# Cleanup of the schedule constants and planner, with per-tile loading of the first input chunk and per-tile storing of the last output chunk

A Trainium2 kernel in raw Bass, reviewed for correctness before it was run.

## The reference

~~~python
import numpy as np
import jax
import jax.numpy as jnp
def _softmax(x, axis=-1):
    return jax.nn.softmax(x, axis=axis)
def _gelu(x):
    return jax.nn.gelu(x, approximate=True)
def _silu(x):
    return jax.nn.silu(x)
def _sigmoid(x):
    return jax.nn.sigmoid(x)
def _layernorm(x, axis=-1, eps=1e-05):
    m = jnp.mean(x, axis=axis, keepdims=True)
    v = jnp.var(x, axis=axis, keepdims=True)
    return (x - m) / jnp.sqrt(v + eps)
def _scatter_add(tgt, idx, src, axis=0):
    return tgt.at[idx].add(src)
def _segment_sum(src, seg, n):
    return jax.ops.segment_sum(src, seg, n)
kernel_name = 'mk_macaron_d1_jaxref_r8_21c69f'
def setup_inputs(seed: int=0):
    np.random.seed(seed)
    _w = jnp.asarray
    def _L0_attn_setup():
        import jax, jax.numpy as jnp
        import numpy as np
        HIDDEN = 256
        HEADS = 16
        HEAD_DIM = HIDDEN // HEADS
        key = jax.random.key(seed)
        kx, kq, kk, kv, ko = jax.random.split(key, 5)
        s = 1.0 / np.sqrt(HIDDEN)
        return {'x': jax.random.normal(kx, (2, 256, HIDDEN), dtype=jnp.float32), 'Wq': jax.random.normal(kq, (HIDDEN, HIDDEN), dtype=jnp.float32) * s, 'Wk': jax.random.normal(kk, (HIDDEN, HIDDEN), dtype=jnp.float32) * s, 'Wv': jax.random.normal(kv, (HIDDEN, HIDDEN), dtype=jnp.float32) * s, 'Wo': jax.random.normal(ko, (HIDDEN, HIDDEN), dtype=jnp.float32) * s}
    _L0_attn_in = _L0_attn_setup()
    def _L0_ffn_setup():
        import jax, jax.numpy as jnp
        import numpy as np
        HID = 256
        INTER = 1024
        NEXP = 8
        TOPK = 2
        EPS = 1e-05
        def _mock_fused_moe(x, selected_experts, routing_weights, expert_weight):
            y = jnp.einsum('bsh,hd->bsd', x, expert_weight)
            scale = routing_weights.sum(axis=-1, keepdims=True)
            return y * scale
        key = jax.random.key(seed)
        ks = jax.random.split(key, 6)
        s = lambda fan_in: 1.0 / np.sqrt(fan_in)
        return {'hidden_states': jax.random.normal(ks[0], (4, 512, HID), dtype=jnp.float32), 'gate_w': jax.random.uniform(ks[1], (HID, NEXP), jnp.float32, -s(HID), s(HID)), 'up_w': jax.random.uniform(ks[2], (HID, INTER), jnp.float32, -s(HID), s(HID)), 'down_w': jax.random.uniform(ks[3], (INTER, HID), jnp.float32, -s(INTER), s(INTER)), 'expert_weight': jax.random.normal(ks[4], (HID, HID), dtype=jnp.float32), 'ln_gamma': jnp.ones((HID,), jnp.float32), 'ln_beta': jnp.zeros((HID,), jnp.float32)}
    _L0_ffn_in = _L0_ffn_setup()
    _d = {'L0_attn_x': _L0_attn_in['x'], 'L0_attn_Wq': _L0_attn_in['Wq'], 'L0_attn_Wk': _L0_attn_in['Wk'], 'L0_attn_Wv': _L0_attn_in['Wv'], 'L0_attn_Wo': _L0_attn_in['Wo'], 'L0_ffn_gate_w': _L0_ffn_in['gate_w'], 'L0_ffn_up_w': _L0_ffn_in['up_w'], 'L0_ffn_down_w': _L0_ffn_in['down_w'], 'L0_ffn_expert_weight': _L0_ffn_in['expert_weight'], 'L0_ffn_ln_gamma': _L0_ffn_in['ln_gamma'], 'L0_ffn_ln_beta': _L0_ffn_in['ln_beta']}
    _x0 = _d['L0_attn_x']
    _d['L0_attn_x'] = jax.random.normal(jax.random.fold_in(jax.random.key(seed), 1), (1, 2048, 256), dtype=_x0.dtype)
    del _x0
    return _d
def reference(L0_attn_x, L0_attn_Wq, L0_attn_Wk, L0_attn_Wv, L0_attn_Wo, L0_ffn_gate_w, L0_ffn_up_w, L0_ffn_down_w, L0_ffn_expert_weight, L0_ffn_ln_gamma, L0_ffn_ln_beta):
    def _L0_attn_ref(x, Wq, Wk, Wv, Wo):
        import jax, jax.numpy as jnp
        import numpy as np
        HIDDEN = 256
        HEADS = 16
        HEAD_DIM = HIDDEN // HEADS
        b, s, _ = x.shape
        def split_heads(t):
            return t.reshape(b, s, HEADS, HEAD_DIM).transpose(0, 2, 1, 3)
        Q = split_heads(x @ Wq.T)
        K = split_heads(x @ Wk.T)
        V = split_heads(x @ Wv.T)
        scores = jnp.einsum('bhqd,bhkd->bhqk', Q, K) / jnp.sqrt(jnp.float32(HEAD_DIM))
        causal = jnp.tril(jnp.ones((s, s), dtype=bool))
        scores = jnp.where(causal, scores, jnp.float32(-jnp.inf))
        attn = jax.nn.softmax(scores, axis=-1)
        out = jnp.einsum('bhqk,bhkd->bhqd', attn, V)
        out = out.transpose(0, 2, 1, 3).reshape(b, s, HIDDEN)
        return out @ Wo.T
    def _L0_ffn_ref(hidden_states, gate_w, up_w, down_w, expert_weight, ln_gamma, ln_beta):
        import jax, jax.numpy as jnp
        import numpy as np
        HID = 256
        INTER = 1024
        NEXP = 8
        TOPK = 2
        EPS = 1e-05
        def _mock_fused_moe(x, selected_experts, routing_weights, expert_weight):
            y = jnp.einsum('bsh,hd->bsd', x, expert_weight)
            scale = routing_weights.sum(axis=-1, keepdims=True)
            return y * scale
        residuals = hidden_states
        logits = jnp.einsum('bsh,he->bse', hidden_states, gate_w)
        routing_weights, selected_experts = jax.lax.top_k(logits, TOPK)
        h = jnp.einsum('bsh,hi->bsi', residuals, up_w)
        h = jnp.square(jax.nn.relu(h))
        shared_out = jnp.einsum('bsi,ih->bsh', h, down_w)
        moe_out = _mock_fused_moe(hidden_states, selected_experts, routing_weights, expert_weight)
        y = shared_out + moe_out
        mu = y.mean(axis=-1, keepdims=True)
        var = jnp.mean(jnp.square(y - mu), axis=-1, keepdims=True)
        return (y - mu) * jax.lax.rsqrt(var + EPS) * ln_gamma + ln_beta
    x = L0_attn_x
    x = x + 0.5 * _L0_ffn_ref(_layernorm(x, axis=-1), L0_ffn_gate_w, L0_ffn_up_w, L0_ffn_down_w, L0_ffn_expert_weight, L0_ffn_ln_gamma, L0_ffn_ln_beta)
    x = x + _L0_attn_ref(_layernorm(x, axis=-1), L0_attn_Wq, L0_attn_Wk, L0_attn_Wv, L0_attn_Wo)
    x = x + 0.5 * _L0_ffn_ref(_layernorm(x, axis=-1), L0_ffn_gate_w, L0_ffn_up_w, L0_ffn_down_w, L0_ffn_expert_weight, L0_ffn_ln_gamma, L0_ffn_ln_beta)
    return x
_drawn_inputs = setup_inputs
def setup_inputs(seed=0):
    import zlib
    import numpy as np
    out = dict(_drawn_inputs(seed))
    spreads = {'L0_ffn_ln_gamma': (1.0, 0.2), 'L0_ffn_ln_beta': (0.0, 0.1)}
    factors = {}
    for name, (base, spread) in spreads.items():
        noise = np.random.default_rng([zlib.crc32(name.encode()), seed]).standard_normal(out[name].shape)
        drawn = base * np.exp(spread * noise) if base else spread * noise
        out[name] = jnp.asarray(drawn.astype(out[name].dtype))
    for name, factor in factors.items():
        out[name] = (out[name] * factor).astype(out[name].dtype)
    return out
~~~

## The kernel before

This version passed the check below.

Parts that the change does not touch are left out, as marked.

~~~python
from contextlib import ExitStack
import concourse.bass as bass
from concourse import mybir
F32 = mybir.dt.float32
F32R = mybir.dt.float32r
BF16 = mybir.dt.bfloat16
ALU = mybir.AluOpType
ACT = mybir.ActivationFunctionType
AX = mybir.AxisListType
P = 128
S = 2048
D = 256
I = 1024
E = 8
H = 16
DH = D // H
KC = D // P
IC = I // P
CH = 512
NC = S // CH
TC = CH // P
NT = S // P
IH = I // 2
G = 4
NG = H // G
YW = D + E
PARTS = 6 * DH
NSH = 3
EPS = 1e-5
LOWEST = -3.0e38
SCALE = float(DH) ** -0.5
KB = 1024
PJ = (2, 3, 6, 7)
STACK0 = 1
IN_C2 = 1
TURN_W = 2
SEL_AT = 1
TURNING = 2
SENDING = 7
PROJ_AT = 7
PROJ_PER = 1
DIAG_COST = 300
PRO = 16
NB = 4
UNITS = [(c, g) for c in range(NC) for g in range(NG)]
NU = len(UNITS)
STEPS = [(u, kt) for u, (c, g) in enumerate(UNITS) for kt in range(TC * c + TC)]
FIRST = [sum(TC * c + TC for c, _ in UNITS[:u]) for u in range(NU + 1)]
PIECES = [(u, i, ch, pair) for u, (c, g) in enumerate(UNITS) for i in range(TC) for ch in range(c + 1) for pair in range(2)]
NR = 2
WARM = 32
TURN_X = 1
LAG = 2
LEAD = 5
STATS_AT = 2
TURN_AFTER = 1
LAST_PROJ = 2
def attention_plan():
    plan, done = [], [0]
    later, turning, sending = {}, {}, {}
    def width(s):
        u, kt = STEPS[s]
        return CH - max(0, P * (kt - TC * UNITS[u][0]))
    step_cost = [G * (2 * width(s) + 60) for s in range(len(STEPS))]
    piece_cost = []
    for u, i, ch, pair in PIECES:
        piece_cost.append(2 * CH + 60 if ch < UNITS[u][0] else 2 * P * (i + 1) + DIAG_COST)
    def at(step, *event):
        later.setdefault(step, []).append(event)
    def turns():
        for w in list(turning):
            turning[w] -= 1
            if turning[w] <= 0 or done[0] == len(PIECES):
                plan.append(("turn", w))
                del turning[w]
                sending[w] = SENDING
    def piece():
        u = PIECES[done[0]][0]
        plan.append(("max", done[0]))
        done[0] += 1
        turns()
        if done[0] == len(PIECES) or PIECES[done[0]][0] != u:
            plan.append(("top", u))
            turning[u] = TURNING
    def tick(force=False):
        if done[0] == len(PIECES):
            turns()
        for w in list(sending):
            sending[w] -= 1
            if not sending[w] or force:
                plan.append(("rows", w))
                del sending[w]
    for u, (c, g) in enumerate(UNITS):
        at(FIRST[u + 1] + LAG + 2, "inv", u)
        if g % 2:
            at(FIRST[u + 1] + LAG + 5, "norm", u)
        if g == NG - 1 and c < NC - 1:
            for k in range(TC):
                at(FIRST[u + 1] + LAG + PROJ_AT + k // PROJ_PER, "proj", (c, k))
    while done[0] < PRO:
        piece()
    tick(True)
    for s, (u, kt) in enumerate(STEPS):
        start, end = FIRST[u], FIRST[u + 1]
        if kt == 0:
            goal = min(len(PIECES), 2 * (FIRST[min(u + 2, NU)] + LEAD)) if u + 1 < NU else len(PIECES)
            ahead = sum(piece_cost[done[0]:goal])
            total = sum(step_cost[start:end - (LEAD if u == NU - 2 else 0)])
            spent = 0
            given = 0
        for j in range(G):
            plan.append(("exp", (s, j)))
            tick()
            if j == 2 and s >= LAG:
                plan.append(("pv", s - LAG))
                if STEPS[s - LAG + 1][0] != STEPS[s - LAG][0]:
                    acc = STEPS[s - LAG][0]
            spent += step_cost[s] / G
            if j == 3 and s >= LAG and STEPS[s - LAG + 1][0] != STEPS[s - LAG][0]:
                plan.append(("acc", STEPS[s - LAG][0]))
            while done[0] < goal and given + piece_cost[done[0]] / 2 <= ahead * spent / total:
                given += piece_cost[done[0]]
                piece()
        if s == end - 1:
            while done[0] < goal:
                piece()
        plan.extend(later.pop(s, []))
        if s == FIRST[NU - 2]:
            plan.append(("norm_x", None))
    for s in range(len(STEPS) - LAG, len(STEPS)):
        if s == len(STEPS) - TURN_X:
            plan.append(("turn_x", None))
        plan.append(("pv", s))
    plan.append(("acc", NU - 1))
    for s in sorted(later):
        plan.extend(later[s])
    return plan
PLAN = attention_plan()
def slots_of(plan):
    uses = [e for e in plan if e[0] in ("max", "turn", "proj")]
    return {e: z for z, e in enumerate(uses)}
SLOT = slots_of(PLAN)
PROJECTED = [SLOT[("proj", (c, TC - 1))] + 1 for c in range(NC - 1)]
SLOTS = len(SLOT)
EARLY = IN_C2 + 2 * TC
EARLY_EVENTS = [[]]
for n_events, planned in enumerate(PLAN):
    EARLY_EVENTS[-1].append(planned)
    if planned in SLOT:
        if len(EARLY_EVENTS) == EARLY:
            break
        EARLY_EVENTS.append([])
MAIN = n_events + 1
def bank_of(z):
    return 0 if z < EARLY else 4 + 2 * (z % 2)
LAST_PIECE = [max(n for n, p in enumerate(PIECES) if p[0] == u) for u in range(NU)]
def build(nc, x_in, wqT, wkT, wvT, woT, gate_w, up_w, down_w, expert_w, gamma, beta, out):
    def at(name, kb, shape, dt):
        return nc.alloc_sbuf_tensor_at(name, shape, dt, offset=16512 + int(kb * KB))
    with ExitStack() as ctx:
        def sem(name):
            return ctx.enter_context(nc.semaphore(name))
# ... lines 163 to 168 left out
        def tiny(name, shape, dt=F32):
# ... lines 170 to 174 left out
            small += -(-size // 32) * 32
            return t
        eps_t = tiny("eps_t", [P, 1])
        stat = tiny("stat", [P, TC, 6])
# ... lines 179 to 189 left out
        WU, WD, WG = KC * I, IC * D, KC * YW
        wall = at("wall", 8, [P, 2 * (WU + WD + WG)], F32R)
        wu = [wall[:, k * WU:(k + 1) * WU].rearrange("p (c n) -> p c n", c=KC) for k in range(2)]
        o = 2 * WU
        wd = [wall[:, o + k * WD:o + (k + 1) * WD].rearrange("p (c n) -> p c n", c=IC) for k in range(2)]
        o += 2 * WD
        wg = [wall[:, o + k * WG:o + (k + 1) * WG].rearrange("p (c n) -> p c n", c=KC) for k in range(2)]
        x = at("x", 52.125, [P, NT, D], F32)
        xn = at("xn", 44.125, [P, 2, TC, D], F32)
        xT = [[at(f"xT{b}{k}", 68.5 + 8 * b + 4 * k, [P, KC, CH], F32R) for k in range(2)] for b in range(2)]
        hT = [at(f"hT{k}", 85 + 16 * k, [P, IC, CH], F32R) for k in range(2)]
        relu = at("relu", 117, [P, NR, CH], F32)
        sq = at("sq", 121, [P, 2, CH], F32)
        moe = at("moe", 125, [P, 2, D], F32)
        y = at("y", 127, [P, 2, D], F32)
        yh = at("yh", 129, [P, 2, D], F32)
        raw_u = at("raw_u", 133, [P, KC, I], F32)
        raw_d = at("raw_d", 141, [P, IC, D], F32)
        raw_g = at("raw_g", 149, [P, KC, YW], F32)
        wp = [[at(f"wp{m}{k}", 154 + 4 * m + 2 * k, [P, KC, D], F32R) for k in range(2)] for m in range(3)]
        xqT = [[at(f"xqT{b}{k}", 178 + 8 * b + 4 * k, [P, KC, CH], F32R) for k in range(2)] for b in range(2)]
        parts = at("parts", 166, [P, NB, 3, CH], BF16)
        rest = at("rest", 194, [P, 2, CH], F32)
        NRE = 2
        Q = at("Q", 8.125, [P, NC, H, CH], BF16)
        K = at("K", 72.125, [P, H, S], BF16)
        V = at("V", 136.125, [P, NT, H, DH + 1], F32)
        pr = at("pr", 154, [P, 3, G, CH], F32)
        sums = at("sums", 178, [P, 2, CH], F32)
        att = at("att", 182, [P, KC, CH], F32)
        rb = at("rb", 186, [P, 2, CH], F32)
        x1t = at("x1t", 190, [P, TC, D], F32)
        mrow = at("mrow", 194, [G * TC, 2, NSH, P], BF16)
        mrest = at("mrest", 195.5, [G * TC, 2, P], F32)
        den = at("den", 196.5, [P, 2, G * CH // P], F32)
        inv = at("inv", 197, [P, 2, G * CH // P], F32)
        raw_w = at("raw_w", 198, [P, 3, KC, D], F32)
        mxp = at("mxp", 204, [P, 3, NC + 1, G, TC], F32)
        neg = at("neg", 206.5, [G * TC, 2, P], F32)
        mcol = at("mcol", 205, [P, 2, G * TC], F32)
        ones = at("ones", 205.25, [NSH, CH], BF16)
        ps = ctx.enter_context(nc.psum_tensor("ps", [P, 8, CH], F32))
        wall_d = nc.dram_tensor("wall_d", (P, 2 * (WU + WD + WG)), F32).ap()
        x1_d = nc.dram_tensor("x1_d", (S, D), F32).ap()
        x2_d = nc.dram_tensor("x2_d", (S, D), F32).ap()
        part_d = nc.dram_tensor("part_d", (2, 3, D, S), BF16).ap()
        sums_d = nc.dram_tensor("sums_d", (NU, G, 32, CH), F32).ap()
        inv_d = nc.dram_tensor("inv_d", (NU, G * CH), F32).ap()
        def rows(ap, c):
            return ap[c * CH:(c + 1) * CH, :].rearrange("(t p) d -> p t d", p=P)
        x_loaded = [[sem(f"x_loaded{f}{c}") for c in range(NC)] for f in range(2)]
        wu_loaded, wv_loaded, wd_loaded, wg_loaded, wp_loaded, wo_loaded, gb_loaded = (sem(n) for n in ("wu_loaded", "wv_loaded", "wd_loaded", "wg_loaded", "wp_loaded", "wo_loaded", "gb_loaded"))
        consts_ready = sem("consts_ready")
        w_hi, w_lo = sem("w_hi"), sem("w_lo")
        wall_stored, wall_back = sem("wall_stored"), sem("wall_back")
        gb_ready = sem("gb_ready")
        eps_ready = sem("eps_ready")
        act_own = sem("act_own")
        dve = sem("dve")
        pool = sem("pool")
        stats_done, mv_ready, sd_ready, xn_ready = sem("stats_done"), sem("mv_ready"), sem("sd_ready"), sem("xn_ready")
        turned, xT_hi, xT_lo = sem("turned"), sem("xT_hi"), sem("xT_lo")
        up_done, relu_done, sq_done, hi_done, lo_done = (sem(n) for n in ("up_done", "relu_done", "sq_done", "hi_done", "lo_done"))
        moe_done, y_done = sem("moe_done"), sem("y_done")
        route_ready, moe_scaled, y_summed = sem("route_ready"), sem("moe_scaled"), sem("y_summed")
        mv2_ready, sd2_ready, yh_ready, x_beta, x_done = (sem(n) for n in ("mv2_ready", "sd2_ready", "yh_ready", "x_beta", "x_done"))
        x1_stored = [sem(f"x1_stored{c}") for c in range(NC)]
        x2_stored = [sem(f"x2_stored{c}") for c in range(NC)]
        out_stored = sem("out_stored")
        pj_done, part_h, rest_done, part_m, part_l = (sem(n) for n in ("pj_done", "part_h", "rest_done", "part_m", "part_l"))
        vj_done, v_done, v_ones = sem("vj_done"), sem("v_done"), sem("v_ones")
        parts_stored = [sem(f"parts_stored{k}") for k in range(NB)]
        qk_loaded = [sem(f"qk_loaded{c}") for c in range(NC)]
        ones_ready, ones_loaded = sem("ones_ready"), sem("ones_loaded")
        at_start = sem("at_start")
        slot_full, slot_free = sem("slot_full"), sem("slot_free")
        top_ready, mrow_ready = sem("top_ready"), sem("mrow_ready")
        m_loaded = [sem(f"m_loaded{k}") for k in range(2)]
        qk_done, exp_done, sel_done, pv_done, acc_out = (sem(n) for n in ("qk_done", "exp_done", "sel_done", "pv_done", "acc_out"))
        sums_stored, den_loaded, inv_ready, inv_stored, norm_done = (sem(n) for n in ("sums_stored", "den_loaded", "inv_ready", "inv_stored", "norm_done"))
        att_loaded = [sem(f"att_loaded{k}") for k in range(NG)]
        rb_loaded = [sem(f"rb_loaded{k}") for k in range(NG)]
        x1t_loaded = sem("x1t_loaded")
        NF = NC
        FT = NC * TC
        def turn_no(phase, c):
            return phase * NC + c
        def diag_before(s):
            return sum(1 for u, kt in STEPS[:s] if kt >= TC * UNITS[u][0])
        DIAG = [diag_before(s) for s in range(len(STEPS) + 1)]
        block = ctx.enter_context(nc.Block())
        @block.sync
        def _(sp):
            sp.dma_start(x[:, 0:TC, :], rows(x_in, 0)).then_inc(x_loaded[0][0], 16)
            for k, loaded in enumerate((wu_loaded, wv_loaded)):
                sp.dma_start(raw_u[:, :, k * IH:(k + 1) * IH], up_w.rearrange("(c p) n -> p c n", p=P)[:, :, k * IH:(k + 1) * IH]).then_inc(loaded, 16)
            sp.dma_start(raw_g[:, :, 0:D], expert_w.rearrange("(c p) n -> p c n", p=P)).then_inc(wg_loaded, 16)
            sp.dma_start(raw_g[:, :, D:YW], gate_w.rearrange("(c p) n -> p c n", p=P)).then_inc(wg_loaded, 16)
            sp.dma_start(raw_d[:], down_w.rearrange("(c p) n -> p c n", p=P)).then_inc(wd_loaded, 16)
            sp.dma_start(x[:, TC:2 * TC, :], rows(x_in, 1)).then_inc(x_loaded[0][1], 16)
            sp.dma_start(gam[:], gamma.rearrange("(a d) -> a d", a=1).broadcast_to([P, D])).then_inc(gb_loaded, 16)
            sp.dma_start(bet[:], beta.rearrange("(a d) -> a d", a=1).broadcast_to([P, D])).then_inc(gb_loaded, 16)
            for c in range(2, NC):
                sp.dma_start(x[:, TC * c:TC * c + TC, :], rows(x_in, c)).then_inc(x_loaded[0][c], 16)
            for m, w in enumerate((wqT, wkT, wvT)):
                sp.dma_start(raw_w[:, m], w.rearrange("(c p) n -> p c n", p=P)).then_inc(wp_loaded, 16)
            sp.dma_start(wo[:], woT.rearrange("(c p) n -> p c n", p=P)).then_inc(wo_loaded, 16)
            sp.wait_ge(w_hi, 4)
            sp.wait_ge(w_lo, 4)
            sp.dma_start(wall_d, wall[:].bitcast(F32)).then_inc(wall_stored, 16)
            for c in range(NC):
                sp.wait_ge(x_done, TC * (c + 1))
                sp.dma_start(rows(x1_d, c), x[:, TC * c:TC * c + TC, :]).then_inc(x1_stored[c], 16)
            sp.wait_ge(wall_stored, 16)
            sp.wait_ge(y_summed, FT)
            for c in range(NC):
                sp.wait_ge(x1_stored[c], 16)
            sp.wait_ge(ones_ready, 1)
            sp.dma_start(K[PARTS:PARTS + NSH].rearrange("r h (a s) -> r (h a) s", s=CH), ones[:].rearrange("r (a s) -> r a s", a=1).broadcast_to([NSH, H * NC, CH])).then_inc(ones_loaded, 16)
            def stack(c):
                for k in range(NB):
                    sp.wait_ge(parts_stored[k], 16 * (c + 1))
                if c == 2:
                    sp.wait_ge(turned, 2 * NC)
                for m, dst in ((0, Q[:, c]), (1, K[:, :, c * CH:(c + 1) * CH])):
                    row = 0
                    for part in range(3):
                        src = part_d[m, :, :, c * CH:(c + 1) * CH]
                        if m == 0:
                            src = src[part:part + 1].broadcast_to([3 - part, D, CH])
                        else:
                            src = src[0:3 - part].rearrange("a (d h) s -> (a d) h s", d=DH)
                        sp.dma_start(dst[row:row + (3 - part) * DH], src).then_inc(qk_loaded[c], 16)
                        row += (3 - part) * DH
            for c in range(NC):
                for w in range(4):
# ... lines 326 to 328 left out
                    sp.dma_start(part_d[m, :, hc * P:(hc + 1) * P, c * CH:(c + 1) * CH].rearrange("a d s -> d a s"),
                                 parts[:, n % NB]).then_inc(parts_stored[n % NB], 16)
                if c == STACK0:
                    stack(0)
            stack(1)
            for k in range(2):
                sp.wait_ge(m_loaded[k], 16 * NSH)
                stack(2 + k)
            for u, (c, g) in enumerate(UNITS):
                if u == 0:
                    sp.wait_ge(vj_done, NT)
                    sp.dma_start(x1t[:], rows(x1_d, 0)).then_inc(x1t_loaded, 16)
                sp.wait_ge(acc_out, u + 1)
                sp.dma_start(sums_d[u].rearrange("j r q -> (j r) q"), sums[:, u % 2]).then_inc(sums_stored, 16)
# ... lines 343 to 349 left out
                if u == NU - 1:
                    sp.wait_ge(qk_done, G * len(STEPS))
                    for k in (1, 2):
                        sp.wait_ge(x2_stored[k], 16)
                        sp.dma_start(x[:, TC * k:TC * k + TC, :], rows(x2_d, k)).then_inc(x_loaded[1][k], 16)
                    sp.dma_start(x[:, TC * (NC - 1):NT, :], rows(x1_d, NC - 1)).then_inc(x_loaded[1][NC - 1], 16)
                sp.wait_ge(inv_ready, u + 1)
                sp.dma_start(inv_d[u].rearrange("(p q) -> p q", p=P), inv[:, u % 2]).then_inc(inv_stored, 16)
                sp.wait_ge(inv_stored, 16 * (u + 1))
                sp.dma_start(rb[64 * (g % 2):64 * (g % 2) + 64, g // 2], inv_d[u].rearrange("(j a q) -> j a q", j=G, a=1).broadcast_to([G, DH, CH])).then_inc(rb_loaded[g], 16)
                if g == 0 and c:
                    sp.wait_ge(slot_free, PROJECTED[c - 1])
                    sp.dma_start(rows(x2_d, c - 1), x1t[:]).then_inc(x2_stored[c - 1], 16)
                    sp.wait_ge(x2_stored[c - 1], 16)
                    if c < NC - 1:
                        sp.dma_start(x1t[:], rows(x1_d, c)).then_inc(x1t_loaded, 16)
                if u == NU - NG:
                    sp.wait_ge(qk_done, G * FIRST[NU - NG])
                    sp.dma_start(x[:, 0:TC, :], rows(x2_d, 0)).then_inc(x_loaded[1][0], 16)
                    sp.dma_start(wall[:].bitcast(F32), wall_d).then_inc(wall_back, 16)
            for c in range(NC):
                sp.wait_ge(x_done, FT + TC * (c + 1))
                sp.dma_start(rows(out, c), x[:, TC * c:TC * c + TC, :]).then_inc(out_stored, 16)
            sp.wait_ge(out_stored, 16 * NC)
        @block.gpsimd
        def _(gp):
            count = [0]
            def link(ins):
                count[0] += 1
                ins.then_inc(pool, 1)
                gp.wait_ge(pool, count[0])
            nc.gpsimd.memset(ident[:], 0.0).then_inc(consts_ready, 1)
            nc.gpsimd.memset(mask[:], 0.0).then_inc(consts_ready, 1)
            gp.wait_ge(consts_ready, 2)
            nc.gpsimd.affine_select(out=ident[:], in_=ident[:], compare_op=ALU.not_equal, fill=1.0, base=0,
                                    pattern=[[-1, P]], channel_multiplier=1).then_inc(consts_ready, 1)
            nc.gpsimd.affine_select(out=mask[:], in_=mask[:], compare_op=ALU.is_ge, fill=LOWEST, base=0,
                                    pattern=[[-1, P]], channel_multiplier=1).then_inc(consts_ready, 1)
            def normalise(u):
# ... lines 389 to 393 left out
            def add_output(v):
                gp.wait_ge(yh_ready, v + 1)
                link(nc.gpsimd.tensor_tensor(yh[:, v % 2], yh[:, v % 2], gam[:], ALU.mult))
                xt = x[:, v % NT]
                nc.gpsimd.tensor_tensor(xt, xt, yh[:, v % 2], ALU.add).then_inc(x_done, 1)
            def ffn(f):
                for c in range(NC):
                    n = NF * f + c
                    for i in range(IC):
                        u = IC * n + i
                        gp.wait_ge(relu_done, u + 1)
                        if u >= 2:
                            gp.wait_ge(lo_done, u - 1)
                        nc.gpsimd.tensor_tensor(sq[:, u % 2], relu[:, u % NR], relu[:, u % NR], ALU.mult).then_inc(sq_done, 1)
                    gp.wait_ge(gb_ready, 2)
                    for j in range(TC):
# ... lines 410 to 415 left out
            ffn(0)
            gp.wait_ge(y_done, FT)
            gp.wait_ge(w_lo, 4)
            gp.wait_ge(w_hi, 4)
            nc.gpsimd.memset(V[:, :, :, DH:DH + 1], 1.0).then_inc(v_ones, 1)
            for n in range(4 * NC):
                gp.wait_ge(part_m, n + 1)
                nc.gpsimd.tensor_tensor(parts[:, n % NB, 2], rest[:, n % NRE], parts[:, n % NB, 1], ALU.subtract).then_inc(part_l, 1)
            def clear_diagonal(s):
                u, kt = STEPS[s]
# ... lines 426 to 432 left out
            for event in PLAN:
                kind, what = event
                if kind == "turn":
# ... lines 436 to 442 left out
                    nc.gpsimd.tensor_tensor(mrow[:, b, 2], mrest[:, b], mrow[:, b, 1], ALU.subtract).then_inc(mrow_ready, 1)
                elif kind == "exp" and what[1] == SEL_AT and what[0]:
                    clear_diagonal(what[0] - 1)
                elif kind == "norm" and what < NU - 1:
                    normalise(what)
            clear_diagonal(len(STEPS) - 1)
            ffn(1)
        @block.scalar
        def _(act):
            def weight_hi(dst, src, loaded, n):
                act.wait_ge(loaded, n)
                nc.scalar.copy(dst, src).then_inc(w_hi, 1)
            def sqrt_of(c_no):
                act.wait_ge(mv_ready, c_no + 1)
                nc.scalar.activation(sd[:], mv[:, :, 1], ACT.Sqrt, bias=eps_t[:, 0:1]).then_inc(sd_ready, 1)
            def turned_hi(c_no, dst):
                act.wait_ge(turned, c_no + 1)
                nc.scalar.copy(dst, ps[:, 0:KC, :]).then_inc(xT_hi, 1)
            def turn_dst(t, part):
                return (xqT if NC <= t < 2 * NC else xT)[t % 2][part][:]
            def ffn(f):
                if not f:
                    sqrt_of(0)
                    weight_hi(wu[0][:, :, 0:IH], raw_u[:, :, 0:IH], wu_loaded, 16)
                    turned_hi(0, turn_dst(0, 0))
                    weight_hi(wu[0][:, :, IH:I], raw_u[:, :, IH:I], wv_loaded, 16)
                def sqrt_of_tile(v):
                    act.wait_ge(mv2_ready, v + 1)
                    nc.scalar.activation(sd2[:, v % 2:v % 2 + 1], mv2[:, v % 2, 1:2], ACT.Sqrt, bias=eps_t[:, 0:1]).then_inc(sd2_ready, 1)
                def square(u):
                    act.wait_ge(relu_done, u + 1)
                    if u >= IC and u % IC == 0:
                        act.wait_ge(y_done, TC * (u // IC))
                    nc.scalar.activation(hT[0][:, u % IC], relu[:, u % NR], ACT.Square).then_inc(hi_done, 1)
                for c in range(NC):
                    n = NF * f + c
                    t = 2 * NC * f + c
                    following = t + 1 < 3 * NC
                    for i in range(IC):
                        u = IC * n + i
                        if n == 0 and i == 4:
                            weight_hi(wg[0], raw_g[:], wg_loaded, 32)
                            weight_hi(wd[0], raw_d[:], wd_loaded, 16)
                        if n == 1 and i == 4:
                            for m in range(3):
                                weight_hi(wp[m][0][:], raw_w[:, m], wp_loaded, 48)
                        act.wait_ge(up_done, u + 1)
                        if u >= NR:
                            act.wait_ge(sq_done, u - NR + 1)
                            act.wait_ge(hi_done, u - NR + 1)
                        nc.scalar.activation(relu[:, u % NR], ps[:, 2 + u % 2, :], ACT.Relu).then_inc(relu_done, 1)
                        if i:
                            square(u - 1)
# ... lines 496 to 498 left out
                    for j in range(TC):
# ... lines 500 to 504 left out
                        if j == 0 and following:
                            sqrt_of(t + 1)
                        if j == TURN_AFTER + 1 and following:
                            if n >= 1:
                                act.wait_ge(y_done, TC * n)
# ... lines 510 to 517 left out
            for c in range(NC):
                following = c + 1 < NC
                def middle_part(n):
                    act.wait_ge(rest_done, n + 1)
                    nc.scalar.copy(parts[:, n % NB, 1], rest[:, n % NRE]).then_inc(part_m, 1)
                for w in range(4):
                    n = 4 * c + w
                    act.wait_ge(pj_done, n + 1)
                    if n >= NB:
                        act.wait_ge(parts_stored[n % NB], 16 * (n // NB))
                    nc.scalar.copy(parts[:, n % NB, 0], ps[:, PJ[n % 4], :]).then_inc(part_h, 1)
                    if w == 3 and following:
                        if c:
# ... lines 531 to 544 left out
            for k in range(NB):
                act.wait_ge(parts_stored[k], 16 * NC)
            act.wait_ge(vj_done, NT)
            act.wait_ge(act_own, 1)
            nc.scalar.activation(scratch[:], eps_t[:], ACT.Exp)
            for kind, what in PLAN:
                if kind == "exp":
                    s, j = what
                    e = G * s + j
                    u, kt = STEPS[s]
                    c = UNITS[u][0]
                    q0 = max(0, P * (kt - TC * c))
                    act.wait_ge(qk_done, e + 1)
                    if s >= 3 and j == 0:
                        act.wait_ge(pv_done, s - 2)
                    nc.scalar.activation(pr[:, s % 3, j, q0:CH], ps[:, e % 3, q0:CH], ACT.Exp, scale=SCALE).then_inc(exp_done, 1)
                elif kind == "norm_x":
                    sqrt_of(2 * NC)
                elif kind == "turn_x":
                    act.wait_ge(qk_done, G * len(STEPS))
                    act.wait_ge(slot_full, SLOTS)
                    turned_hi(2 * NC, turn_dst(2 * NC, 0))
                elif kind == "acc":
                    c, g = UNITS[what]
                    act.wait_ge(pv_done, FIRST[what + 1])
                    if what >= 2:
                        act.wait_ge(sums_stored, 16 * (what - 1))
                    nc.scalar.copy(sums[:, what % 2], ps[:, 3, :]).then_inc(acc_out, 1)
                elif kind == "rows":
                    c, g = UNITS[what]
                    act.wait_ge(mrow_ready, what + 1)
                    for a in range(NSH):
                        act.dma_start(Q[PARTS + a:PARTS + a + 1, c, G * g:G * g + G, :].rearrange("o j (i q) -> o (j i) q", q=P),
                                      mrow[:, what % 2, a, :]).then_inc(m_loaded[what % 2], 16)
            ffn(1)
        @block.vector
        def _(v_):
            count = [0]
            def link(ins):
                count[0] += 1
                ins.then_inc(dve, 1)
                v_.wait_ge(dve, count[0])
            def weight_lo(dst, src, hi, n, loaded=None, value=0):
                v_.wait_ge(w_hi, n)
                nc.vector.tensor_tensor(dst, src, hi.bitcast(F32), ALU.subtract).then_inc(w_lo, 1)
            def ln_stats(t, j):
                c = t % NC
                if j == 0:
                    if NC <= t < 2 * NC:
                        v_.wait_ge(x_done, TC * (c + 1))
                    else:
                        v_.wait_ge(x_loaded[t // (2 * NC)][c], 16)
                    if t == 3 * NC - 1:
                        v_.wait_ge(slot_free, SLOTS + TC)
                nc.vector.bn_stats(stat[:, j], x[:, TC * c + j]).then_inc(stats_done, 1)
            def ln_mean(t):
                v_.wait_ge(stats_done, TC * (t + 1))
                for j in range(TC):
                    last = nc.vector.bn_aggr(mv[:, j], stat[:, j])
                last.then_inc(mv_ready, 1)
            def ln_rows(t):
                v_.wait_ge(sd_ready, t + 1)
                link(nc.vector.reciprocal(rs[:], sd[:]))
                if t >= 2:
                    v_.wait_ge(turned, t - 1)
                for j in range(TC):
                    last = nc.vector.tensor_scalar(xn[:, t % 2, j], x[:, TC * (t % NC) + j], mv[:, j, 0:1], rs[:, j:j + 1],
                                                   ALU.subtract, ALU.mult)
                last.then_inc(xn_ready, 1)
            def layer_norm(t):
# ... lines 615 to 618 left out
            def turn_dst(t, part):
                return (xqT if NC <= t < 2 * NC else xT)[t % 2][part][:]
            def turned_lo(t):
                v_.wait_ge(xT_hi, t + 1)
                nc.vector.tensor_tensor(turn_dst(t, 1), ps[:, 0:KC, :], turn_dst(t, 0).bitcast(F32), ALU.subtract).then_inc(xT_lo, 1)
            def halve_gamma_beta():
                v_.wait_ge(gb_loaded, 32)
                nc.vector.tensor_scalar(gam[:], gam[:], 0.5, None, ALU.mult).then_inc(gb_ready, 1)
                nc.vector.tensor_scalar(bet[:], bet[:], 0.5, None, ALU.mult).then_inc(gb_ready, 1)
            def ffn(f):
                first = 2 * NC * f
                if not f:
                    layer_norm(0)
                    weight_lo(wu[1][:, :, 0:IH], raw_u[:, :, 0:IH], wu[0][:, :, 0:IH], 1)
                    turned_lo(first)
                    weight_lo(wu[1][:, :, IH:I], raw_u[:, :, IH:I], wu[0][:, :, IH:I], 2)
                def normalised(v):
                    k = v % 2
                    v_.wait_ge(sd2_ready, v + 1)
                    link(nc.vector.reciprocal(rs2[:, k:k + 1], sd2[:, k:k + 1]))
                    if v >= 2:
                        v_.wait_ge(x_done, v - 1)
                    nc.vector.tensor_scalar(yh[:, k], y[:, k], mv2[:, k, 0:1], rs2[:, k:k + 1], ALU.subtract, ALU.mult).then_inc(yh_ready, 1)
                    if v % TC == TC - 1:
                        v_.wait_ge(yh_ready, v + 1)
                        link(nc.vector.tensor_tensor(yh[:, k], yh[:, k], gam[:], ALU.mult))
                        v_.wait_ge(x_beta, v + 1)
                        nc.vector.tensor_tensor(x[:, v % NT], x[:, v % NT], yh[:, k], ALU.add).then_inc(x_done, 1)
                for c in range(NC):
                    n = NF * f + c
# ... lines 649 to 692 left out
            def inverse(u):
                v_.wait_ge(den_loaded, 16 * (u + 1))
                if u >= 2:
                    v_.wait_ge(inv_stored, 16 * (u - 1))
                nc.vector.reciprocal(inv[:, u % 2], den[:, u % 2]).then_inc(inv_ready, 1)
            def projected(c, k, z):
                v_.wait_ge(slot_full, z + 1)
# ... lines 700 to 702 left out
                else:
                    v_.wait_ge(x_loaded[1][c], 16)
                    xt = x[:, TC * c + k, :]
                nc.vector.tensor_tensor(xt, ps[:, bank_of(z), 0:D], xt, ALU.add).then_inc(slot_free, 1)
# ... lines 707 to 724 left out
            def maxima(event):
# ... lines 726 to 728 left out
                elif kind == "top":
                    c = UNITS[what][0]
                    v_.wait_ge(slot_free, SLOT[("max", LAST_PIECE[what])] + 1)
                    nc.vector.tensor_reduce(mcol[:, what % 2], mxp[:, what % 3, 0:c + 2].rearrange("p s j i -> p (j i) s"), AX.X,
                                            ALU.max).then_inc(top_ready, 1)
                elif kind == "turn":
                    z = SLOT[event]
                    v_.wait_ge(slot_full, z + 1)
                    if what >= 2:
                        v_.wait_ge(mrow_ready, what - 1)
                    nc.vector.tensor_scalar(neg[:, what % 2], ps[0:G * TC, bank_of(z), 0:P], -1.0, None, ALU.mult).then_inc(slot_free, 1)
            def early(n):
                for event in EARLY_EVENTS[n]:
# ... lines 742 to 749 left out
            for c in range(NC):
                t = NC + c
                following = c + 1 < NC
                for w in range(4):
                    n = 4 * c + w
                    v_.wait_ge(part_h, n + 1)
                    if n >= NRE:
                        v_.wait_ge(part_l, n - NRE + 1)
                    nc.vector.tensor_tensor(rest[:, n % NRE], ps[:, PJ[n % 4], :], parts[:, n % NB, 0], ALU.subtract).then_inc(rest_done, 1)
                    if c == NC - 1:
                        early(IN_C2 + w)
# ... lines 761 to 787 left out
        def _(pe):
            def turn(t):
# ... lines 790 to 797 left out
                mm.then_inc(turned, 1)
            def product(dst, lhs, rhs, chunks):
                n = 0
                for k in chunks:
# ... lines 802 to 900 left out
            for c in range(NC):
                t = NC + c
                if c == 0:
                    pe.wait_ge(relu_done, IC * NF)
                    pe.wait_ge(y_summed, FT)
                pe.wait_ge(xT_hi, t + 1)
                pe.wait_ge(xT_lo, t + 1)
# ... lines 908 to 919 left out
                for j in range(TC):
# ... lines 921 to 930 left out
                    if c == NC - 1:
                        early(IN_C2 + TC + j)
            pe.wait_ge(v_done, NT)
            pe.wait_ge(rest_done, 4 * NC)
            pe.wait_ge(slot_free, EARLY)
            pe.wait_ge(at_start, 2)
            pe.wait_ge(ones_loaded, 16)
            pe.wait_ge(wo_loaded, 16)
            for event in PLAN[MAIN:]:
                kind, what = event
# ... lines 941 to 971 left out
                elif kind == "turn_x":
                    pe.wait_ge(exp_done, G * len(STEPS))
                    turn(2 * NC)
            ffn(1)
def kernel(L0_attn_x, L0_attn_Wq, L0_attn_Wk, L0_attn_Wv, L0_attn_Wo, L0_ffn_gate_w, L0_ffn_up_w, L0_ffn_down_w,
# ... lines 977 to 996 left out
    args = [nc.dram_tensor(f"in_{n}", a.shape, mybir.dt.from_np(a.dtype), kind="ExternalInput").ap() for n, a in arrays.items()]
    res = nc.dram_tensor("res", (S, D), F32, kind="ExternalOutput").ap()
# ... lines 999 to 1002 left out
~~~

## The change

The change groups the tuning constants, drops unused names and parameters, and replaces the planner's one-element list with a nonlocal counter, leaving the attention plan as it was. It also shortens both ends of the kernel. The first 512 rows of x arrive as four 128-row DMAs with a semaphore each, so layer-norm statistics can begin on the first tile. The last 512 output rows leave as four 128-row DMAs, each issued when its tile is finished.

~~~diff
--- before.py
+++ after.py
@@ -1,6 +1,5 @@
 from contextlib import ExitStack
-import concourse.bass as bass
 from concourse import mybir
 F32 = mybir.dt.float32
 F32R = mybir.dt.float32r
 BF16 = mybir.dt.bfloat16
@@ -29,35 +28,36 @@
 EPS = 1e-5
 LOWEST = -3.0e38
 SCALE = float(DH) ** -0.5
 KB = 1024
+NR = 2
+NRE = 2
+NB = 4
 PJ = (2, 3, 6, 7)
-STACK0 = 1
-IN_C2 = 1
-TURN_W = 2
-SEL_AT = 1
-TURNING = 2
-SENDING = 7
-PROJ_AT = 7
-PROJ_PER = 1
-DIAG_COST = 300
-PRO = 16
-NB = 4
 UNITS = [(c, g) for c in range(NC) for g in range(NG)]
 NU = len(UNITS)
 STEPS = [(u, kt) for u, (c, g) in enumerate(UNITS) for kt in range(TC * c + TC)]
 FIRST = [sum(TC * c + TC for c, _ in UNITS[:u]) for u in range(NU + 1)]
 PIECES = [(u, i, ch, pair) for u, (c, g) in enumerate(UNITS) for i in range(TC) for ch in range(c + 1) for pair in range(2)]
-NR = 2
 WARM = 32
-TURN_X = 1
+STATS_AT = 2
+TURN_AFTER = 1
+TURN_W = 2
+STACK0 = 1
+IN_C2 = 1
+LAST_PROJ = 2
 LAG = 2
 LEAD = 5
-STATS_AT = 2
-TURN_AFTER = 1
-LAST_PROJ = 2
+PRO = 16
+DIAG_COST = 300
+TURNING = 2
+SENDING = 7
+SEL_AT = 1
+INV_AT, NORM_AT, PROJ_AT = 2, 5, 7
+TURN_X = 1
 def attention_plan():
-    plan, done = [], [0]
+    plan = []
+    done = 0
     later, turning, sending = {}, {}, {}
     def width(s):
         u, kt = STEPS[s]
         return CH - max(0, P * (kt - TC * UNITS[u][0]))
@@ -69,61 +69,60 @@
         later.setdefault(step, []).append(event)
     def turns():
         for w in list(turning):
             turning[w] -= 1
-            if turning[w] <= 0 or done[0] == len(PIECES):
+            if turning[w] <= 0 or done == len(PIECES):
                 plan.append(("turn", w))
                 del turning[w]
                 sending[w] = SENDING
     def piece():
-        u = PIECES[done[0]][0]
-        plan.append(("max", done[0]))
-        done[0] += 1
+        nonlocal done
+        u = PIECES[done][0]
+        plan.append(("max", done))
+        done += 1
         turns()
-        if done[0] == len(PIECES) or PIECES[done[0]][0] != u:
+        if done == len(PIECES) or PIECES[done][0] != u:
             plan.append(("top", u))
             turning[u] = TURNING
     def tick(force=False):
-        if done[0] == len(PIECES):
+        if done == len(PIECES):
             turns()
         for w in list(sending):
             sending[w] -= 1
             if not sending[w] or force:
                 plan.append(("rows", w))
                 del sending[w]
     for u, (c, g) in enumerate(UNITS):
-        at(FIRST[u + 1] + LAG + 2, "inv", u)
+        at(FIRST[u + 1] + LAG + INV_AT, "inv", u)
         if g % 2:
-            at(FIRST[u + 1] + LAG + 5, "norm", u)
+            at(FIRST[u + 1] + LAG + NORM_AT, "norm", u)
         if g == NG - 1 and c < NC - 1:
             for k in range(TC):
-                at(FIRST[u + 1] + LAG + PROJ_AT + k // PROJ_PER, "proj", (c, k))
-    while done[0] < PRO:
+                at(FIRST[u + 1] + LAG + PROJ_AT + k, "proj", (c, k))
+    while done < PRO:
         piece()
     tick(True)
     for s, (u, kt) in enumerate(STEPS):
         start, end = FIRST[u], FIRST[u + 1]
         if kt == 0:
             goal = min(len(PIECES), 2 * (FIRST[min(u + 2, NU)] + LEAD)) if u + 1 < NU else len(PIECES)
-            ahead = sum(piece_cost[done[0]:goal])
+            ahead = sum(piece_cost[done:goal])
             total = sum(step_cost[start:end - (LEAD if u == NU - 2 else 0)])
             spent = 0
             given = 0
         for j in range(G):
             plan.append(("exp", (s, j)))
             tick()
             if j == 2 and s >= LAG:
                 plan.append(("pv", s - LAG))
-                if STEPS[s - LAG + 1][0] != STEPS[s - LAG][0]:
-                    acc = STEPS[s - LAG][0]
             spent += step_cost[s] / G
             if j == 3 and s >= LAG and STEPS[s - LAG + 1][0] != STEPS[s - LAG][0]:
                 plan.append(("acc", STEPS[s - LAG][0]))
-            while done[0] < goal and given + piece_cost[done[0]] / 2 <= ahead * spent / total:
-                given += piece_cost[done[0]]
+            while done < goal and given + piece_cost[done] / 2 <= ahead * spent / total:
+                given += piece_cost[done]
                 piece()
         if s == end - 1:
-            while done[0] < goal:
+            while done < goal:
                 piece()
         plan.extend(later.pop(s, []))
         if s == FIRST[NU - 2]:
             plan.append(("norm_x", None))
@@ -209,9 +208,8 @@
         wp = [[at(f"wp{m}{k}", 154 + 4 * m + 2 * k, [P, KC, D], F32R) for k in range(2)] for m in range(3)]
         xqT = [[at(f"xqT{b}{k}", 178 + 8 * b + 4 * k, [P, KC, CH], F32R) for k in range(2)] for b in range(2)]
         parts = at("parts", 166, [P, NB, 3, CH], BF16)
         rest = at("rest", 194, [P, 2, CH], F32)
-        NRE = 2
         Q = at("Q", 8.125, [P, NC, H, CH], BF16)
         K = at("K", 72.125, [P, H, S], BF16)
         V = at("V", 136.125, [P, NT, H, DH + 1], F32)
         pr = at("pr", 154, [P, 3, G, CH], F32)
@@ -236,10 +234,11 @@
         sums_d = nc.dram_tensor("sums_d", (NU, G, 32, CH), F32).ap()
         inv_d = nc.dram_tensor("inv_d", (NU, G * CH), F32).ap()
         def rows(ap, c):
             return ap[c * CH:(c + 1) * CH, :].rearrange("(t p) d -> p t d", p=P)
+        tile_loaded = [sem(f"tile_loaded{k}") for k in range(TC)]
         x_loaded = [[sem(f"x_loaded{f}{c}") for c in range(NC)] for f in range(2)]
-        wu_loaded, wv_loaded, wd_loaded, wg_loaded, wp_loaded, wo_loaded, gb_loaded = (sem(n) for n in ("wu_loaded", "wv_loaded", "wd_loaded", "wg_loaded", "wp_loaded", "wo_loaded", "gb_loaded"))
+        wu_loaded, wu2_loaded, wd_loaded, wg_loaded, wp_loaded, wo_loaded, gb_loaded = (sem(n) for n in ("wu_loaded", "wu2_loaded", "wd_loaded", "wg_loaded", "wp_loaded", "wo_loaded", "gb_loaded"))
         consts_ready = sem("consts_ready")
         w_hi, w_lo = sem("w_hi"), sem("w_lo")
         wall_stored, wall_back = sem("wall_stored"), sem("wall_back")
         gb_ready = sem("gb_ready")
@@ -271,18 +270,17 @@
         rb_loaded = [sem(f"rb_loaded{k}") for k in range(NG)]
         x1t_loaded = sem("x1t_loaded")
         NF = NC
         FT = NC * TC
-        def turn_no(phase, c):
-            return phase * NC + c
         def diag_before(s):
             return sum(1 for u, kt in STEPS[:s] if kt >= TC * UNITS[u][0])
         DIAG = [diag_before(s) for s in range(len(STEPS) + 1)]
         block = ctx.enter_context(nc.Block())
         @block.sync
         def _(sp):
-            sp.dma_start(x[:, 0:TC, :], rows(x_in, 0)).then_inc(x_loaded[0][0], 16)
-            for k, loaded in enumerate((wu_loaded, wv_loaded)):
+            for k in range(TC):
+                sp.dma_start(x[:, k, :], x_in[k * P:(k + 1) * P, :]).then_inc(tile_loaded[k], 16)
+            for k, loaded in enumerate((wu_loaded, wu2_loaded)):
                 sp.dma_start(raw_u[:, :, k * IH:(k + 1) * IH], up_w.rearrange("(c p) n -> p c n", p=P)[:, :, k * IH:(k + 1) * IH]).then_inc(loaded, 16)
             sp.dma_start(raw_g[:, :, 0:D], expert_w.rearrange("(c p) n -> p c n", p=P)).then_inc(wg_loaded, 16)
             sp.dma_start(raw_g[:, :, D:YW], gate_w.rearrange("(c p) n -> p c n", p=P)).then_inc(wg_loaded, 16)
             sp.dma_start(raw_d[:], down_w.rearrange("(c p) n -> p c n", p=P)).then_inc(wd_loaded, 16)
@@ -366,12 +364,15 @@
                 if u == NU - NG:
                     sp.wait_ge(qk_done, G * FIRST[NU - NG])
                     sp.dma_start(x[:, 0:TC, :], rows(x2_d, 0)).then_inc(x_loaded[1][0], 16)
                     sp.dma_start(wall[:].bitcast(F32), wall_d).then_inc(wall_back, 16)
-            for c in range(NC):
+            for c in range(NC - 1):
                 sp.wait_ge(x_done, FT + TC * (c + 1))
                 sp.dma_start(rows(out, c), x[:, TC * c:TC * c + TC, :]).then_inc(out_stored, 16)
-            sp.wait_ge(out_stored, 16 * NC)
+            for k in range(NT - TC, NT):
+                sp.wait_ge(x_done, FT + k + 1)
+                sp.dma_start(out[k * P:(k + 1) * P, :], x[:, k, :]).then_inc(out_stored, 16)
+            sp.wait_ge(out_stored, 16 * (NC - 1 + TC))
         @block.gpsimd
         def _(gp):
             count = [0]
             def link(ins):
@@ -464,9 +465,9 @@
                 if not f:
                     sqrt_of(0)
                     weight_hi(wu[0][:, :, 0:IH], raw_u[:, :, 0:IH], wu_loaded, 16)
                     turned_hi(0, turn_dst(0, 0))
-                    weight_hi(wu[0][:, :, IH:I], raw_u[:, :, IH:I], wv_loaded, 16)
+                    weight_hi(wu[0][:, :, IH:I], raw_u[:, :, IH:I], wu2_loaded, 16)
                 def sqrt_of_tile(v):
                     act.wait_ge(mv2_ready, v + 1)
                     nc.scalar.activation(sd2[:, v % 2:v % 2 + 1], mv2[:, v % 2, 1:2], ACT.Sqrt, bias=eps_t[:, 0:1]).then_inc(sd2_ready, 1)
                 def square(u):
@@ -583,20 +584,22 @@
             def link(ins):
                 count[0] += 1
                 ins.then_inc(dve, 1)
                 v_.wait_ge(dve, count[0])
-            def weight_lo(dst, src, hi, n, loaded=None, value=0):
+            def weight_lo(dst, src, hi, n):
                 v_.wait_ge(w_hi, n)
                 nc.vector.tensor_tensor(dst, src, hi.bitcast(F32), ALU.subtract).then_inc(w_lo, 1)
             def ln_stats(t, j):
                 c = t % NC
                 if j == 0:
                     if NC <= t < 2 * NC:
                         v_.wait_ge(x_done, TC * (c + 1))
-                    else:
+                    elif t:
                         v_.wait_ge(x_loaded[t // (2 * NC)][c], 16)
                     if t == 3 * NC - 1:
                         v_.wait_ge(slot_free, SLOTS + TC)
+                if t == 0:
+                    v_.wait_ge(tile_loaded[j], 16)
                 nc.vector.bn_stats(stat[:, j], x[:, TC * c + j]).then_inc(stats_done, 1)
             def ln_mean(t):
                 v_.wait_ge(stats_done, TC * (t + 1))
                 for j in range(TC):
~~~

## The check

The check is the build for the chip, then a run in the instruction-level simulator with its race detector on. The run must end, and the outputs must be finite and agree with the reference within bounds. The ways it can end:

A. it passes
B. a data race: two accesses to the same memory (SBUF, PSUM or DRAM) that nothing orders, a PSUM bank conflict among them
C. a semaphore race: a wait that different increments can meet, or an increment or clear that is not ordered with a wait and can change what the wait sees
D. deadlock or hang: instructions wait on each other for ever, whether the build finds the cycle, the simulator stops, or the run times out
E. NaN or inf turns up in an output or on the way
F. wrong values: finite, but they differ from the reference by more than the check allows
G. a read of memory that was never written or still holds another tile's data, or an access out of bounds
H. the build refuses the kernel: no space, an operand or instruction that the hardware rules do not allow, or a check of the builder such as low-precision accumulation
I. the chip stops the program with an error

## The review, before the run

**Planner.** `done` as a `nonlocal` keeps the old order: append, increment, then `turns()`. `piece_cost[done]` is read only after `done < goal`. `INV_AT, NORM_AT, PROJ_AT = 2, 5, 7` are the old literals. `PROJ_PER` was 1, so `PROJ_AT + k` is unchanged. The removed `acc` was never read in the planner. PLAN, SLOT and EARLY are therefore identical.

**Removed names.** `bass`, `turn_no`, `wv_loaded` and the extra parameters of `weight_lo` have no remaining use in the shown lines. The hidden lines leave a small risk of a NameError or TypeError. `NRE` as a global is still visible inside `build`.

**First load.** Each of the four DMAs writes `x[:, k, :]` and raises its own `tile_loaded[k]` by 16, so no two DMAs in flight share a count. For t = 0, `elif t:` skips `x_loaded[0][0]`, which nothing raises now. Each `bn_stats` on tile j first passes `v_.wait_ge(tile_loaded[j], 16)`. `ln_rows` reads all four tiles later on the same engine, behind `stats_done`, `mv_ready` and `sd_ready`. Phases t = 1..3 and t = 8..11 still use `x_loaded[t // 8][c]`, which are still raised. A hidden wait on `x_loaded[0][0]` would hang, but no shown line has one.

**Semaphore and size budget.** About 100 semaphores become 104, against the 256 on the core, of which some are reserved. SBUF offsets are untouched. `x_in[k*P:(k+1)*P, :]` and `out[k*P:(k+1)*P, :]` are [128, 256], matching `x[:, k, :]`, and tile k of x holds rows 128k onward, as `rows()` laid them out.

**Output count.** Three chunk DMAs and four tile DMAs raise `out_stored` by 16 each, 112 in all. The wait is `16 * (NC - 1 + TC)` = 112. Only the full total is awaited, so sharing this semaphore is safe.

**Last store: the place that deserves the least trust.** The new wait is `sp.wait_ge(x_done, FT + k + 1)` for k = 12..15, that is 29, 30, 31, 32. It treats `x_done` as a list of tiles finished in order, but two engines raise it. GpSimd raises it in `add_output(v)`. VectorE raises it in `normalised(v)` under `if v % TC == TC - 1`. In the last chunk, tiles v = 28, 29, 30 belong to GpSimd and v = 31 to VectorE.

- 29 and 30 are sound. Tile 27's vector increment precedes `yh_ready` for tile 28 on VectorE, and GpSimd adds 28 and 29 in order.
- 31 is doubtful. Before tile 31, VectorE waits for `x_done >= v - 1` = 30, which covers tiles 0..29 only. It then waits for its own `yh_ready` and for `x_beta >= 32`. None of these names GpSimd's final add into tile 30.
- If GpSimd adds beta for tile 31 before `add_output(30)`, both engines can then raise `x_done` from 30 to 31. The DMA of x tile 14 may start on VectorE's increment while GpSimd is still adding into that tile.
- 32 needs both increments and is sound.

Only GpSimd program order could save it: beta of tile 31 issued after `add_output(30)`, so that `x_beta` carries the order. That loop body is not shown. Adding beta for all tiles ahead of the outputs is the natural reason for a separate `x_beta`.

The old code did not depend on this. Its stores waited for whole chunks, `TC * (c + 1)`, which need all four increments. The per-tile `v_.wait_ge(x_done, v - 1)` at a chunk boundary is covered anyway, because the next chunk's squares come after `add_output` on GpSimd and VectorE needs those squares first. The earlier pass therefore proves nothing about the order of increments 31 and 32.

Timing in the simulator probably finishes tile 30 first, so values would agree. A detector that asks which increments can meet the wait would still object.

**Numerics.** The arithmetic is unchanged.

Chances: A 41%, B 6%, C 46%, D 2%, E 0.5%, F 1%, G 0.5%, H 2.5%, I 0.5%.

Forecast: C

## The result

The version failed with a semaphore race.

~~~text
SemaphoreRace: DVE (I-5496) increments semaphore 150:x_done from 31 to 32 and is not ordered after SP (I-421)'s wait for it >= 31, which can be met by Pool (I-1107) (incremented it to 31) and also by this update: on hardware the wait may pass after either.
~~~

## The repair

A later version passed the same check. Against the failing version:

~~~diff
--- before.py
+++ after.py
@@ -362,22 +362,23 @@
                     if c < NC - 1:
                         sp.dma_start(x1t[:], rows(x1_d, c)).then_inc(x1t_loaded, 16)
                 if u == NU - NG:
                     sp.wait_ge(qk_done, G * FIRST[NU - NG])
                     sp.dma_start(x[:, 0:TC, :], rows(x2_d, 0)).then_inc(x_loaded[1][0], 16)
                     sp.dma_start(wall[:].bitcast(F32), wall_d).then_inc(wall_back, 16)
             for c in range(NC - 1):
                 sp.wait_ge(x_done, FT + TC * (c + 1))
                 sp.dma_start(rows(out, c), x[:, TC * c:TC * c + TC, :]).then_inc(out_stored, 16)
-            for k in range(NT - TC, NT):
-                sp.wait_ge(x_done, FT + k + 1)
-                sp.dma_start(out[k * P:(k + 1) * P, :], x[:, k, :]).then_inc(out_stored, 16)
-            sp.wait_ge(out_stored, 16 * (NC - 1 + TC))
+            for k in (0, 2):
+                t = NT - TC + k
+                sp.wait_ge(x_done, FT + t + 2)
+                sp.dma_start(rows(out, NC - 1)[:, k:k + 2], x[:, t:t + 2, :]).then_inc(out_stored, 16)
+            sp.wait_ge(out_stored, 16 * (NC + 1))
         @block.gpsimd
         def _(gp):
             count = [0]
             def link(ins):
                 count[0] += 1
                 ins.then_inc(pool, 1)
                 gp.wait_ge(pool, count[0])
             nc.gpsimd.memset(ident[:], 0.0).then_inc(consts_ready, 1)
             nc.gpsimd.memset(mask[:], 0.0).then_inc(consts_ready, 1)
~~~

## Why

**The fault.** It lies in the new loop of final stores:

`for k in range(NT - TC, NT):`
`sp.wait_ge(x_done, FT + k + 1)`

With FT = 16 and k = 12..15, SP waits for 29, 30, 31 and 32. Each wait is meant to say that tile k of the second feed-forward pass is finished. A semaphore only counts, so that holds only if its increments come in tile order.

Two engines raise `x_done`. GpSimd does so in `add_output(v)`. VectorE does so in `normalised(v)`, under `if v % TC == TC - 1`. In the last chunk v is 28..31, so VectorE raises it for v = 31. The calls of `add_output` are among the lines left out, but the totals fit only if GpSimd takes 28, 29 and 30.

**The message.** 31 is asked for only at k = 14. The 32nd increment comes from DVE, so it is v = 31. The increment to 31 comes from Pool, so it is v = 30. In this run tile 30 finished first, but nothing the checker found makes that order certain.

Before tile 31 is written, VectorE passes `v_.wait_ge(x_done, v - 1)`, which is 30 and covers tiles 0..29. Its later waits name its own `yh_ready` and `dve`, and `x_beta`. Unless `x_beta` carries an order (see Not settled), either engine may make the next increment from 30. If VectorE makes it, SP's wait for 31 passes while GpSimd may still be adding into `x[:, 14, :]`, the tile that the DMA then reads.

**The other three waits** are sound.

- 29 and 30: the increment for tile 27 precedes the work on tile 28 on VectorE. The increment for tile 31 cannot come before 30 is reached. GpSimd raises its own two in order.
- 32: it needs every increment.

**The repair.** The four waits become two, `sp.wait_ge(x_done, FT + t + 2)` with t = 12 and 14, that is 30 and 32. At 30, tiles 28 and 29 are done and VectorE's last increment is excluded by its own wait for 30. At 32, the order of the last two increments no longer matters. Each wait now covers the two tiles its DMA reads, so this cures the fault and does not merely silence the check.

The slice `rows(out, NC - 1)[:, k:k + 2]` and the closing `16 * (NC + 1)` = 80 follow from the new DMA count, three chunks plus two pairs. The old closing count of 112 was right for seven DMAs.

A smaller repair would keep four DMAs and raise only the wait for k = 14 to `FT + NT` (not run).

**Unrelated lines.** The planner rewrite, the moved constants, the removed names and the `tile_loaded` semaphores all stay in the version that passed.

**Not settled.** The lines that raise `x_beta`, by all signs on GpSimd, are left out. If beta for tile 31 were added after `add_output(30)` in program order, `x_beta >= 32` would order the two increments. Two passing runs suggest that the checker would then stay quiet. The old wait for 4 and the repaired wait for 30 can both be followed by another engine's increment that SP has not acknowledged, yet that increment is ordered behind the one that met the wait, and neither was reported. This is an inference from those passes, not something the message states.

## On a chip

Harm is possible unless the left-out lines fix the order: if VectorE's increment came first, the DMA could store rows 1792..1919 before GpSimd's last addition had landed, giving wrong values and no error. This rests on the code's waits and on the Trainium skill's architecture page, which says that engines run independently and synchronise only through semaphores. How often the order would flip is shown nowhere, and in the simulated run tile 30 came first.

## The review in hindsight

The forecast and the cause were right. The deciding step was to ask who raises `x_done` instead of only adding up the increments: "It treats `x_done` as a list of tiles finished in order, but two engines raise it." The review then tested each of the four waits separately and found 31 the only doubtful one, with GpSimd's tile 30 and VectorE's tile 31 as the rival increments. The tool message names those two engines' increments, to 31 and to 32.

It also foresaw that the simulated order would be the harmless one and that the checker would object all the same. The message agrees: Pool had made the increment to 31.

The remaining doubt, whether `x_beta` carries the order, was stated openly and hangs on lines left out above. That explains the 41% left on a pass and is no real flaw. The note that whole-chunk waits "need all four increments" explained why the earlier pass gave no cover, and it points to the repair, which waits only at counts where the set of finished tiles is certain.

## What to carry to other kernels

When a wait is made finer, list every engine that increments the semaphore and ask, for each new threshold, which sets of increments can add up to it. A count that is safe at a chunk boundary can be ambiguous one step earlier if two engines raise it. Look for thresholds where the set is certain and holds every tile about to be read, or give each engine its own semaphore and check that the reader waits on each one it depends on (the second way not run here). A run in which the increments happen to come in order does not close the question.
